# Adding the last expert tile's output with one-hot matmuls instead of an accumulating scatter, plus an earlier context step on the Pool queue

A Trainium2 kernel in raw Bass, reviewed for correctness before it was run.

## The reference

~~~python
import numpy as np
import jax
import jax.numpy as jnp
def _softmax(x, axis=-1):
    return jax.nn.softmax(x, axis=axis)
def _gelu(x):
    return jax.nn.gelu(x, approximate=True)
def _silu(x):
    return jax.nn.silu(x)
def _sigmoid(x):
    return jax.nn.sigmoid(x)
def _layernorm(x, axis=-1, eps=1e-05):
    m = jnp.mean(x, axis=axis, keepdims=True)
    v = jnp.var(x, axis=axis, keepdims=True)
    return (x - m) / jnp.sqrt(v + eps)
def _scatter_add(tgt, idx, src, axis=0):
    return tgt.at[idx].add(src)
def _segment_sum(src, seg, n):
    return jax.ops.segment_sum(src, seg, n)
kernel_name = 'mk_decoder_postln_d1_seqx_r8_076132'
def setup_inputs(seed: int=0):
    np.random.seed(seed)
    _w = jnp.asarray
    def _rec_inputs():
        import jax
        import jax.numpy as jnp
        _rk = jax.random.key(seed)
        x = -0.0003929 + 0.9999 * jax.random.normal(jax.random.fold_in(_rk, 1), (16, 56, 256), jnp.float32)
        _lenS = 56 - jax.random.randint(jax.random.fold_in(_rk, 7), (16,), 0, max(1, 56 // 4) + 1, jnp.int32)
        _lenS2 = 1500 - jax.random.randint(jax.random.fold_in(_rk, 8), (16,), 0, max(1, 1500 // 4) + 1, jnp.int32)
        _ctx_2048P = jax.random.normal(jax.random.fold_in(_rk, 11), (16, 16, 256), jnp.float32)
        _ctx_2048c = jax.random.dirichlet(jax.random.fold_in(_rk, 511), 0.3 * jnp.ones((16,), jnp.float32), (16, 1500))
        _ctx_2048t = jnp.einsum('bsk,bkd->bsd', _ctx_2048c, _ctx_2048P)
        _ctx_2048t = _ctx_2048t * jax.lax.rsqrt(jnp.mean(jnp.square(_ctx_2048t)) + 1e-12) * 0.953939
        ctx_2048 = -0.000514642 + 1.00011 * (_ctx_2048t + 0.3 * jax.random.normal(jax.random.fold_in(_rk, 611), (16, 1500, 256), jnp.float32))
        return (x, ctx_2048)
    x, ctx_2048 = _rec_inputs()
    def _L0_attn_setup():
        import jax, jax.numpy as jnp
        import numpy as np
        EMB = 256
        HEADS = 16
        HEAD_DIM = EMB // HEADS
        MIN_WINDOW = 64
        MAX_WINDOW = 32
        ROPE_BASE = 10000.0
        def _rotate_half(t):
            x1 = t[..., ::2]
            x2 = t[..., 1::2]
            return jnp.stack((-x2, x1), axis=-1).reshape(t.shape)
        def _rope_tables(seq_len, dtype):
            inv_freq = 1.0 / ROPE_BASE ** (jnp.arange(0, HEAD_DIM, 2, dtype=jnp.float32) / HEAD_DIM)
            pos = jnp.arange(seq_len, dtype=jnp.float32)
            freqs = jnp.outer(pos, inv_freq)
            emb = jnp.concatenate([freqs, freqs], axis=-1)
            return (jnp.cos(emb)[None, None].astype(dtype), jnp.sin(emb)[None, None].astype(dtype))
        def _forward(x, w_qkv, w_out, w_c1, w_c2):
            B, S, _ = x.shape
            scale = HEAD_DIM ** (-0.5)
            qkv = x @ w_qkv.T
            qkv = qkv.reshape(B, S, 3, HEADS, HEAD_DIM).transpose(2, 0, 3, 1, 4)
            q, k, v = (qkv[0], qkv[1], qkv[2])
            cos, sin = _rope_tables(S, x.dtype)
            q = q * cos + _rotate_half(q) * sin
            k = k * cos + _rotate_half(k) * sin
            scores = jnp.einsum('bhqd,bhkd->bhqk', q, k) * scale
            var = jnp.var(x.reshape(B, -1), axis=1, ddof=1)
            var_norm = jax.nn.sigmoid(var * 10.0 - 5.0)
            x_mean = x.mean(axis=1)
            hidden = jax.nn.silu(x_mean @ w_c1.T)
            learned = jax.nn.sigmoid(hidden @ w_c2.T)[:, 0]
            complexity = (var_norm + learned) / 2.0
            window_f = MIN_WINDOW + complexity * (MAX_WINDOW - MIN_WINDOW)
            window = window_f.mean().astype(jnp.int32)
            window = jnp.maximum(jnp.minimum(window, S), MIN_WINDOW)
            pos = jnp.arange(S)
            rel = pos[:, None] - pos[None, :]
            keep = (rel >= 0) & (rel < window)
            scores = jnp.where(keep[None, None], scores, -jnp.inf)
            attn = jax.nn.softmax(scores, axis=-1)
            out = jnp.einsum('bhqk,bhkd->bhqd', attn, v)
            out = out.transpose(0, 2, 1, 3).reshape(B, S, EMB)
            return out @ w_out.T
        key = jax.random.key(seed)
        ks = jax.random.split(key, 5)
        B, S = (2, 256)
        x = jax.random.normal(ks[0], (B, S, EMB), dtype=jnp.float32)
        w_qkv = jax.random.normal(ks[1], (3 * EMB, EMB), dtype=jnp.float32) * EMB ** (-0.5)
        w_out = jax.random.normal(ks[2], (EMB, EMB), dtype=jnp.float32) * EMB ** (-0.5)
        w_c1 = jax.random.normal(ks[3], (EMB // 4, EMB), dtype=jnp.float32) * 0.1 * EMB ** (-0.5)
        w_c2 = jax.random.normal(ks[4], (1, EMB // 4), dtype=jnp.float32) * 0.1 * (EMB // 4) ** (-0.5)
        return {'x': x, 'w_qkv': w_qkv, 'w_out': w_out, 'w_c1': w_c1, 'w_c2': w_c2}
    _L0_attn_all = _L0_attn_setup()
    _L0_attn_in = {k: v for k, v in _L0_attn_all.items() if k in ('w_qkv', 'w_out', 'w_c1', 'w_c2')}
    del _L0_attn_all
    def _L0_xattn_setup():
        import jax, jax.numpy as jnp
        import numpy as np
        NUM_HEADS = 16
        def _qdq(x):
            s = jnp.maximum(jnp.max(jnp.abs(x), axis=-1, keepdims=True) / 127.0, 1e-08)
            return jnp.clip(jnp.round(x / s), -127.0, 127.0) * s
        key = jax.random.key(seed)
        ks = jax.random.split(key, 8)
        B, N, M, D = (2, 512, 64, 256)
        w_std = 0.02
        return {'x': jax.random.normal(ks[0], (B, N, D), jnp.float32), 'cond': jax.random.normal(ks[1], (B, M, D), jnp.float32), 'wq': jax.random.normal(ks[2], (D, D), jnp.float32) * w_std, 'bq': jax.random.normal(ks[3], (D,), jnp.float32) * w_std, 'wkv': jax.random.normal(ks[4], (2 * D, D), jnp.float32) * w_std, 'bkv': jax.random.normal(ks[5], (2 * D,), jnp.float32) * w_std, 'wp': jax.random.normal(ks[6], (D, D), jnp.float32) * w_std, 'bp': jax.random.normal(ks[7], (D,), jnp.float32) * w_std}
    _L0_xattn_all = _L0_xattn_setup()
    _L0_xattn_in = {k: v for k, v in _L0_xattn_all.items() if k in ('wq', 'bq', 'wkv', 'bkv', 'wp', 'bp')}
    del _L0_xattn_all
    def _L0_ffn_setup():
        import jax, jax.numpy as jnp
        import numpy as np
        B, S, D, F, E, K = (2, 256, 256, 1024, 8, 2)
        key = jax.random.key(seed)
        k0, k1, k2, k3 = jax.random.split(key, 4)
        scale = lambda k, shape, fan_in: jax.random.normal(k, shape, jnp.float32) * fan_in ** (-0.5)
        return {'inputs': jax.random.normal(k0, (B, S, D), jnp.float32), 'gate_w': scale(k1, (D, E), D), 'gate_b': jnp.zeros((E,), jnp.float32), 'w1': scale(k2, (E, D, F), D), 'b1': jnp.zeros((E, F), jnp.float32), 'w2': scale(k3, (E, F, D), F), 'b2': jnp.zeros((E, D), jnp.float32)}
    _L0_ffn_all = _L0_ffn_setup()
    _L0_ffn_in = {k: v for k, v in _L0_ffn_all.items() if k in ('gate_w', 'gate_b', 'w1', 'b1', 'w2', 'b2')}
    del _L0_ffn_all
    return {'x': x, 'ctx_2048': ctx_2048, 'L0_attn_w_qkv': _L0_attn_in['w_qkv'], 'L0_attn_w_out': _L0_attn_in['w_out'], 'L0_attn_w_c1': _L0_attn_in['w_c1'], 'L0_attn_w_c2': _L0_attn_in['w_c2'], 'L0_xattn_wq': _L0_xattn_in['wq'], 'L0_xattn_bq': _L0_xattn_in['bq'], 'L0_xattn_wkv': _L0_xattn_in['wkv'], 'L0_xattn_bkv': _L0_xattn_in['bkv'], 'L0_xattn_wp': _L0_xattn_in['wp'], 'L0_xattn_bp': _L0_xattn_in['bp'], 'L0_ffn_gate_w': _L0_ffn_in['gate_w'], 'L0_ffn_gate_b': _L0_ffn_in['gate_b'], 'L0_ffn_w1': _L0_ffn_in['w1'], 'L0_ffn_b1': _L0_ffn_in['b1'], 'L0_ffn_w2': _L0_ffn_in['w2'], 'L0_ffn_b2': _L0_ffn_in['b2']}
def reference(x, ctx_2048, L0_attn_w_qkv, L0_attn_w_out, L0_attn_w_c1, L0_attn_w_c2, L0_xattn_wq, L0_xattn_bq, L0_xattn_wkv, L0_xattn_bkv, L0_xattn_wp, L0_xattn_bp, L0_ffn_gate_w, L0_ffn_gate_b, L0_ffn_w1, L0_ffn_b1, L0_ffn_w2, L0_ffn_b2):
    import jax
    import jax.numpy as jnp
    def _L0_attn_ref(x, w_qkv, w_out, w_c1, w_c2):
        import jax, jax.numpy as jnp
        import numpy as np
        EMB = 256
        HEADS = 16
        HEAD_DIM = EMB // HEADS
        MIN_WINDOW = 64
        MAX_WINDOW = 32
        ROPE_BASE = 10000.0
        def _rotate_half(t):
            x1 = t[..., ::2]
            x2 = t[..., 1::2]
            return jnp.stack((-x2, x1), axis=-1).reshape(t.shape)
        def _rope_tables(seq_len, dtype):
            inv_freq = 1.0 / ROPE_BASE ** (jnp.arange(0, HEAD_DIM, 2, dtype=jnp.float32) / HEAD_DIM)
            pos = jnp.arange(seq_len, dtype=jnp.float32)
            freqs = jnp.outer(pos, inv_freq)
            emb = jnp.concatenate([freqs, freqs], axis=-1)
            return (jnp.cos(emb)[None, None].astype(dtype), jnp.sin(emb)[None, None].astype(dtype))
        def _forward(x, w_qkv, w_out, w_c1, w_c2):
            B, S, _ = x.shape
            scale = HEAD_DIM ** (-0.5)
            qkv = x @ w_qkv.T
            qkv = qkv.reshape(B, S, 3, HEADS, HEAD_DIM).transpose(2, 0, 3, 1, 4)
            q, k, v = (qkv[0], qkv[1], qkv[2])
            cos, sin = _rope_tables(S, x.dtype)
            q = q * cos + _rotate_half(q) * sin
            k = k * cos + _rotate_half(k) * sin
            scores = jnp.einsum('bhqd,bhkd->bhqk', q, k) * scale
            var = jnp.var(x.reshape(B, -1), axis=1, ddof=1)
            var_norm = jax.nn.sigmoid(var * 10.0 - 5.0)
            x_mean = x.mean(axis=1)
            hidden = jax.nn.silu(x_mean @ w_c1.T)
            learned = jax.nn.sigmoid(hidden @ w_c2.T)[:, 0]
            complexity = (var_norm + learned) / 2.0
            window_f = MIN_WINDOW + complexity * (MAX_WINDOW - MIN_WINDOW)
            window = window_f.mean().astype(jnp.int32)
            window = jnp.maximum(jnp.minimum(window, S), MIN_WINDOW)
            pos = jnp.arange(S)
            rel = pos[:, None] - pos[None, :]
            keep = (rel >= 0) & (rel < window)
            scores = jnp.where(keep[None, None], scores, -jnp.inf)
            attn = jax.nn.softmax(scores, axis=-1)
            out = jnp.einsum('bhqk,bhkd->bhqd', attn, v)
            out = out.transpose(0, 2, 1, 3).reshape(B, S, EMB)
            return out @ w_out.T
        return _forward(x, w_qkv, w_out, w_c1, w_c2)
    def _L0_xattn_ref(x, cond, wq, bq, wkv, bkv, wp, bp):
        import jax, jax.numpy as jnp
        import numpy as np
        NUM_HEADS = 16
        def _qdq(x):
            s = jnp.maximum(jnp.max(jnp.abs(x), axis=-1, keepdims=True) / 127.0, 1e-08)
            return jnp.clip(jnp.round(x / s), -127.0, 127.0) * s
        B, N, C = x.shape
        M = cond.shape[1]
        H = NUM_HEADS
        Dh = C // H
        q = _qdq(x) @ _qdq(wq).T + bq
        kv = cond @ wkv.T + bkv
        k, v = jnp.split(kv, 2, axis=-1)
        q = q.reshape(B, N, H, Dh)
        k = k.reshape(B, M, H, Dh)
        v = v.reshape(B, M, H, Dh)
        scale = 1.0 / np.sqrt(Dh)
        attn = jax.nn.softmax(jnp.einsum('bnhd,bmhd->bhnm', q, k) * scale, axis=-1)
        o = jnp.einsum('bhnm,bmhd->bnhd', attn, v).reshape(B, N, C)
        out = _qdq(o) @ _qdq(wp).T + bp
        return out
    def _L0_ffn_ref(inputs, gate_w, gate_b, w1, b1, w2, b2):
        import jax, jax.numpy as jnp
        import numpy as np
        B, S, D, F, E, K = (2, 256, 256, 1024, 8, 2)
        x = inputs.reshape(-1, inputs.shape[-1])
        n = x.shape[0]
        gate_probs = jax.nn.softmax(x @ gate_w + gate_b, axis=-1)
        weights, selected = jax.lax.top_k(gate_probs, K)
        weights = weights / jnp.sum(weights, axis=-1, keepdims=True)
        comb = jnp.zeros((n, E), x.dtype).at[jnp.arange(n)[:, None], selected].set(weights)
        h = jax.nn.gelu(jnp.einsum('nd,edf->enf', x, w1) + b1[:, None, :])
        expert_out = jnp.einsum('enf,efd->end', h, w2) + b2[:, None, :]
        out = jnp.einsum('ne,end->nd', comb, expert_out)
        return out.reshape(inputs.shape[:-1] + (out.shape[-1],))
    x = _layernorm(x + _L0_attn_ref(x, L0_attn_w_qkv, L0_attn_w_out, L0_attn_w_c1, L0_attn_w_c2), axis=-1)
    x = _layernorm(x + _L0_xattn_ref(x, ctx_2048, L0_xattn_wq, L0_xattn_bq, L0_xattn_wkv, L0_xattn_bkv, L0_xattn_wp, L0_xattn_bp), axis=-1)
    x = _layernorm(x + _L0_ffn_ref(x, L0_ffn_gate_w, L0_ffn_gate_b, L0_ffn_w1, L0_ffn_b1, L0_ffn_w2, L0_ffn_b2), axis=-1)
    return x
_drawn_inputs = setup_inputs
def setup_inputs(seed=0):
    import zlib
    import numpy as np
    out = dict(_drawn_inputs(seed))
    spreads = {'L0_ffn_gate_b': (0.0, 0.1), 'L0_ffn_b1': (0.0, 0.1), 'L0_ffn_b2': (0.0, 0.1)}
    factors = {'L0_xattn_wq': 4.407, 'L0_xattn_bq': 157.537}
    for name, (base, spread) in spreads.items():
        noise = np.random.default_rng([zlib.crc32(name.encode()), seed]).standard_normal(out[name].shape)
        drawn = base * np.exp(spread * noise) if base else spread * noise
        out[name] = jnp.asarray(drawn.astype(out[name].dtype))
    for name, factor in factors.items():
        out[name] = (out[name] * factor).astype(out[name].dtype)
    return out
~~~

## The kernel before

This version passed the check below.

Parts that the change does not touch are left out, as marked.

~~~python
from contextlib import ExitStack
import math
import numpy as np
import concourse.bass as bass
from concourse import mybir
ALU = mybir.AluOpType
ACT = mybir.ActivationFunctionType
AX = mybir.AxisListType
F32 = mybir.dt.float32
F32R = mybir.dt.float32r
BF16 = mybir.dt.bfloat16
F16 = mybir.dt.float16
U32 = mybir.dt.uint32
I32 = mybir.dt.int32
B, S, D = 16, 56, 256
M = 1500
H, DH = 16, 16
E, F = 8, 1024
P = 128
CH = D // P
SP = 64
TILES = B * SP // P
HG = P // DH
PD = 2 * DH
KS = 3 * PD
KA = KS + 2
PAIRS = H // 2
QW = 2 * S
VW = DH + 1
CHUNKS, MC = 3, 500
MT = 125
TPC = MC // MT
UNITS = 4 * CHUNKS
FT = F // P
A_STEPS = 15
GT = 2 * B * S // P + E - 1
REGION = B * S // P
XT = E * REGION + GT - 2 * B * S // P
DUMP = XT * P
ROUTE = 14
EARLY = 5
XW = D + 4
EPS = 1e-5
ROUND = 12582912.0
SHIFT = 4096.0
MASKED = -1e30
BANK_S = 0
BANK_T = 3
BANK_O = 5
BANK_KV = 6
XG_BANK, H_BANK = 0, 1
Y_BANKS = (6, 5)
BANK_A = 7
W_BANKS = ((BANK_S + 1, BANK_S + 2), (BANK_T, BANK_T + 1))
def decoder_layer(nc, x_tok, x_T, ctx_T, w_qkv_T, w_out_T, wq, bq_row, w_kv_T, bk_col, bv_row, wp, bp_row,
                  gate_w, gate_b_row, w1, b1, w2, b2, rope_cos, rope_sin, head_mask, pair_mask, causal, ident, iota_row, sel,
                  before, valid, dump, iota_tiles, out):
    with ExitStack() as ctx:
        def sb(name, shape, dt=F32):
            return ctx.enter_context(nc.sbuf_tensor(name, shape, dt))[:]
        def sem(name):
            return ctx.enter_context(nc.semaphore(name))
        ps = ctx.enter_context(nc.psum_tensor("ps", [P, 8, 512], F32))
# ... lines 64 to 124 left out
        def sb(name, shape, dt=F32):
            return attention.enter_context(nc.sbuf_tensor(name, shape, dt))[:]
# ... lines 127 to 202 left out
        w_int = [spare[:, 256 * n:256 * n + 256].bitcast(BF16).rearrange("p (c n) -> p c n", c=CH) for n in (8, 9)]
        w_diag = [spare[:, 256 * n:256 * n + 256].rearrange("p (c n) -> p c n", c=CH) for n in (10, 11)]
        before32 = staging[:, CH * 2 * D:CH * 2 * D + P]
        w_am = sm[:, 0:CH, 0:2]
        w_s = sm[:, CH:2 * CH, 0:2]
        w_rs = sm[:, 2 * CH:3 * CH, 0:2]
        attention.close()
        sb = whole
        w2_sb = sb("w2_sb", [P, E, FT, D])
        sb("to_keys", [P, 496])
        w1_sb = sb("w1_sb", [P, 2, CH, F])
        xg = sb("xg", [P, 2, XW])
        xgT = sb("xgT", [P, 2, CH, P])
        y_sb = sb("y_sb", [P, 2, D])
        sb("to_values", [P, 6392])
        b2_all = sb("b2_all", [P, E, D])
        hT = sb("hT", [P, 2, FT, P])
        g_b2 = sb("g_b2", [P, 4, D])
        kv_in = sem("kv_in")
        dec_in = sem("dec_in")
        small_in = sem("small_in")
        w_nat_in = sem("w_nat_in")
        x_in = sem("x_in")
        ctx_in = [sem(f"ctx_in{k}") for k in range(2)]
        out_done = sem("out_done")
        set_dve = sem("set_dve")
        set_pe = sem("set_pe")
        set_act = sem("set_act")
        set_pool = sem("set_pool")
        ctx_hi_done = sem("ctx_hi_done")
        ctx_lo_done = sem("ctx_lo_done")
        unit_done = sem("unit_done")
        k_hi_done = sem("k_hi_done")
        unit_out = sem("unit_out")
        s_done = sem("s_done")
        max_done = sem("max_done")
        s_part = sem("s_part")
# ... lines 240 to 306 left out
        b_rstd_done = sem("b_rstd_done")
        b_x2_done = sem("b_x2_done")
        b_x2_kept = sem("b_x2_kept")
        b_tx2_done = sem("b_tx2_done")
        b_x2T_done = sem("b_x2T_done")
        b_gate_done = sem("b_gate_done")
        b_lg_done = sem("b_lg_done")
        p_dve = sem("p_dve")
        p_pe = sem("p_pe")
        p_pool = sem("p_pool")
        count_early = sem("count_early")
        w2_in = sem("w2_in")
        w2_ahead = sem("w2_ahead")
        route = sem("route")
        w1_in = [sem(f"w1_in{i}") for i in range(2)]
        xs_zeroed = sem("xs_zeroed")
        sums_set = sem("sums_set")
        sums_last = sem("sums_last")
        tail_set = sem("tail_set")
        spare_zeroed = sem("spare_zeroed")
        scattered = sem("scattered")
        scattered_last = sem("scattered_last")
        xg_in = [sem(f"xg_in{i}") for i in range(2)]
        b1_in = sem("b1_in")
        b2_in = sem("b2_in")
        added = sem("added")
        gate_step = sem("gate_step")
        gate_done = sem("gate_done")
        row_read = sem("row_read")
        tx_done = sem("tx_done")
        xgT_done = sem("xgT_done")
        m1_done = sem("m1_done")
        b1_out = sem("b1_out")
        gelu_done = sem("gelu_done")
        m2_done = sem("m2_done")
        y_ready = sem("y_ready")
        sum_in = [sem(f"sum_in{q}") for q in range(TILES // 2)]
        f_mean = sem("f_mean")
# ... lines 345 to 349 left out
        k_dram = nc.dram_tensor("k_dram", (CH + 1, P, 2, MC), F16).ap()
        xs = nc.dram_tensor("xs", (DUMP + 2 * TILES * P, XW), F32).ap()
        sums = nc.dram_tensor("sums", ((TILES + 1) * P, D), F32).ap()
# ... lines 353 to 355 left out
        FOR_KV = [(wkv_raw, w_kv_T), (bk_sb[:], bk_col), (bv_b[:], bv_row)]
        FOR_DEC = [(wqkv_sb[:], w_qkv_T), (cos_sb[:], rope_cos), (sin_sb[:], rope_sin), (id32[:], ident),
                   (hmask[:], head_mask), (pmask[:], pair_mask), (causal_sb[:], causal), (wout_sb[:], w_out_T)]
        SMALL = [(bq_b[:], bq_row), (bp_b[:], bp_row), (gw_sb[:], gate_w),
                 (gb_b[:], gate_b_row), (sel_sb[:], sel), (before32, before), (valid_sb[:], valid),
                 (dump_sb[:], dump), (iota_t[:], iota_tiles), (iota8[:], iota_row)]
        KEYS, VALUES = (0, 1), (2, 3)
        FIRST_UNITS = {0: (1,), 2: (2,), 4: (3, 4), 9: (5, 6), 12: (7,), 13: (8,)}
        W_GRID, W_INT, W_SCALED = (2, 10), (6, 17), 17
        UNIT = ((0, 0), (0, 2), (0, 1), (0, 3), (1, 2), (1, 0), (2, 0), (1, 3), (1, 1), (2, 2), (2, 3), (2, 1))
        KEY_UNITS = [u for u in range(UNITS) if UNIT[u][1] in KEYS]
        C_FREE = (9 - UNITS, 0, 4)
# ... lines 368 to 377 left out
        B_SLOTS = {5: 1, 6: 2, 9: 3, 10: 4, 11: 5, 13: 6, 14: 7, 15: 8}
        B_TAILS = {2: 0, 9: 3}
        B_TAILS_BEHIND = {2: 1, 8: 2}
        B_SLOTS_LAST = {4: 1, 5: 2, 8: 4, 9: 5, 10: 6, 11: 7, 12: 8}
        B_TAILS_LAST = {2: 0, 6: 2, 7: 3}
        B_TAILS_BEHIND_LAST = {2: 1}
        A_AT = {s: s - 1 for s in range(1, 6)} | {8: 5, 9: 6, 10: 8} | {s: s - 2 for s in range(11, 2 + A_STEPS)}
        A_AT_ACT = {s: k for s, k in A_AT.items() if k not in (4, 9)} | {6: 4, 12: 9}
        A_AT_DVE = {s: k for s, k in A_AT.items() if k not in (5, 6, 8)} | {7: 5}
# ... lines 387 to 389 left out
        def _(dve):
            V = nc.vector
# ... lines 392 to 550 left out
            def b_step(k, t):
# ... lines 552 to 559 left out
                elif k == 6:
# ... lines 561 to 572 left out
                    for i in range(2):
                        V.tensor_scalar(r_sel[:, i], iota8[:], r_idxf[:, i:i + 1], valid_sb[:], ALU.is_equal, ALU.mult).then_inc(route, 1)
                    dve.wait_ge(route, n + 6)
                    V.tensor_tensor(oh16[:], r_sel[:, 0], r_sel[:, 1], ALU.add).then_inc(route, 1)
# ... lines 577 to 623 left out
            def row_tails():
                dve.wait_ge(set_pool, 16)
                V.tensor_reduce(p_back[:, 0:1], before16[:], AX.X, ALU.add).then_inc(tail_set, 1)
                dve.wait_ge(tail_set, 1)
                V.tensor_scalar(p_back[:, 1:2], p_back[:, 0:1], -1.0, float(P), ALU.mult, ALU.add).then_inc(tail_set, 1)
                V.tensor_scalar(p_back[:, 2:3], p_back[:, 0:1], -1.0, float((TILES + 1) * P - 1), ALU.mult, ALU.add).then_inc(tail_set, 1)
                dve.wait_ge(tail_set, 3)
                V.tensor_scalar(rows_all[:, :, D], iota_t[:, 0:TILES], float(P), p_back[:, 1:2], ALU.mult, ALU.add).then_inc(tail_set, 1)
                V.tensor_copy(rows_all[:, :, D + 3], zeros[:, 0:TILES]).then_inc(tail_set, 1)
            n = [0]
# ... lines 634 to 769 left out
            V.tensor_scalar(bq_b[:], bq_b[:], DH ** -0.5, None, ALU.mult).then_inc(set_dve, 1)
            V.tensor_scalar(base8[:], iota8[:], float(REGION * P), None, ALU.mult).then_inc(set_dve, 1)
            dve.wait_ge(set_dve, W_SCALED)
            unit_step(0, 0, 6)
# ... lines 774 to 793 left out
            def gate(g):
                row, q = xg[:, g % 2], g % 4
                one = slice(q, q + 1)
                if g == EARLY:
                    dve.wait_ge(p_dve, at["late tiles known"])
                V.scalar_tensor_tensor(g_num[:, one], row[:, D + 2:D + 3], e_sum[:, g:g + 1], row[:, D + 1:D + 2],
                                       ALU.is_equal, ALU.max).then_inc(gate_step, 1)
                V.tensor_scalar(g_den[:, one], row[:, D + 1:D + 2], 1.0, None, ALU.add).then_inc(gate_step, 1)
                V.tensor_scalar(g_spare[:, one], row[:, D:D + 1], 0.5, p_back[:, 2:3], ALU.is_lt, ALU.mult).then_inc(gate_step, 1)
# ... lines 803 to 807 left out
            def y_step(g):
# ... lines 809 to 817 left out
                if g > 1:
                    dve.wait_ge(added, 16 * (g - 1))
                V.scalar_tensor_tensor(y_sb[:, g % 2], ps[:, Y_BANKS[g % 2], 0:D], g_gate[:, q:q + 1], g_b2[:, q],
                                       ALU.mult, ALU.add).then_inc(y_ready, 1)
            last = TILES - 1
            xgT_step(0)
# ... lines 824 to 831 left out
            b_tail(2, last)
            b_tail(3, last)
            xgT_step(2)
            gate(2)
            y_step(1)
            b_step(5, last)
            b_step(6, last)
            dve.wait_ge(p_pe, TILES + 1)
            b_step(7, last)
            xgT_step(3)
            gate(3)
            late_table()
            y_step(2)
            for g in range(3, GT):
                if g + 1 < GT:
                    xgT_step(g + 1)
                    gate(g + 1)
                y_step(g)
            def normalise(q):
                dve.wait_ge(f_rstd, q + 1)
                for t in (2 * q, 2 * q + 1):
                    V.tensor_scalar(o_all[:, t], acc[:, t], mv8[:, t, 0:1], sm[:, 5, t:t + 1],
                                    ALU.subtract, ALU.mult).then_inc(f_out[q], 1)
            for q in range(TILES // 2):
                two = slice(2 * q, 2 * q + 2)
                dve.wait_ge(sum_in[q], 16)
                for t in (2 * q, 2 * q + 1):
                    V.bn_stats(st8[:, t], acc[:, t]).then_inc(f_stat, 1)
                for t in (2 * q, 2 * q + 1):
                    dve.wait_ge(f_stat, 2 * q + t + 1)
                    V.bn_aggr(mv8[:, t], st8[:, t]).then_inc(f_stat, 1)
                dve.wait_ge(f_stat, 4 * q + 4)
                V.tensor_scalar(sm[:, 4, two], mv8[:, two, 1], EPS, None, ALU.add).then_inc(f_var, 1)
                if q % 2 == 0:
                    V.tensor_scalar(sm[:, 6, two], mv8[:, two, 0], -1.0, None, ALU.mult).then_inc(f_mean, 1)
                if q == 2:
                    normalise(1)
            normalise(3)
        @block.sync
        def _(sp):
            for dst, src in FOR_KV:
                sp.dma_start(dst, src[:]).then_inc(kv_in, 16)
            def load_x(t, first=False):
                if not first:
                    sp.wait_ge(a_y_done, t)
# ... lines 877 to 918 left out
            def keep_x2(t, kept):
                sp.wait_ge(b_x2_kept, kept)
                sp.dma_start(sums_tiles[bass.ds(t, 1)].rearrange("a p n -> (a p) n"),
                             acc[:, bass.ds(t, 1)].rearrange("p a n -> p (a n)")).then_inc(sums_set, 16)
            def two_batches(it, first=False, last=False):
                for j in range(2):
# ... lines 925 to 957 left out
            def load_xg(g):
                rows = bass.ds(sp.value_load(r_tab[0:1, g:g + 1], min_val=0, max_val=XT - 1), 1)
                if g >= 2:
                    sp.wait_ge(row_read, g - 1)
                sp.dma_start(xg[:, g % 2], xs_tiles[rows].rearrange("a p n -> (a p) n")).then_inc(xg_in[g % 2], 16)
            sp.wait_ge(st_done, CHUNKS * PAIRS * (B - 1))
            sp.wait_ge(p_dve, at["early tiles known"])
            sp.wait_ge(scattered, 16 * 2 * (TILES - 1))
            load_xg(0)
            load_xg(1)
            load_w1(0)
            load_w1(1)
            sp.wait_ge(pv_done, PAIRS * (B - 1))
            sp.wait_ge(qbd_done, 2 * B)
            sp.dma_start(b2_all[:], b2.unsqueeze(0).to_broadcast([P, E, D])).then_inc(b2_in, 16)
            for g in range(2, EARLY):
                load_xg(g)
                load_w1(g)
            sp.wait_ge(b_x2_kept, TILES)
            sp.dma_start(sums_tiles[TILES - 1], acc[:, TILES - 1]).then_inc(sums_last, 16)
            sp.wait_ge(p_dve, at["late tiles known"])
            sp.wait_ge(spare_zeroed, 16)
            sp.wait_ge(scattered_last, 16 * 2)
            for g in range(EARLY, GT):
                load_xg(g)
                load_w1(g)
            sp.wait_ge(added, 16 * GT)
            for q in range(TILES // 2):
                sp.dma_start(acc[:, 2 * q:2 * q + 2], sums_tiles[2 * q:2 * q + 2].rearrange("t p n -> p t n")).then_inc(sum_in[q], 16)
            out_rows = out.rearrange("(t j) p n -> j p t n", j=2)
            for q in range(TILES // 2):
                two = slice(2 * q, 2 * q + 2)
                sp.wait_ge(f_out[q], 2)
                for j in range(2):
                    sp.dma_start(out_rows[j, :, two], o_all[SP * j:SP * j + S, two]).then_inc(out_done, 16)
            sp.wait_ge(out_done, 16 * TILES)
        @block.gpsimd
        def _(pool):
            nc.gpsimd.memset(ones[:], 1.0).then_inc(set_pool, 1)
            nc.gpsimd.memset(neg_half[:], -0.5).then_inc(set_pool, 1)
            nc.gpsimd.memset(a_vb[:], 0.0).then_inc(set_pool, 1)
            nc.gpsimd.memset(ones16[:], 1.0).then_inc(set_pool, 1)
            nc.gpsimd.memset(zeros[:], 0.0).then_inc(set_pool, 1)
            nc.gpsimd.memset(ohsum[:], 0.0).then_inc(set_pool, 1)
            nc.gpsimd.memset(euler[:], math.e).then_inc(set_pool, 1)
# ... lines 1003 to 1009 left out
            nc.gpsimd.memset(v_sb[:, 0, :, :, DH:VW], 1.0).then_inc(set_pool, 1)
            def ctx_lo_step(b, j, c, first=False):
                if not first:
                    pool.wait_ge(unit_done, UNITS * b + C_FREE[c])
# ... lines 1014 to 1035 left out
            def qbd_step(t, j, h, first=False):
# ... lines 1037 to 1040 left out
                nc.gpsimd.tensor_tensor(
                    qbd[0:KS, j, 4 * h:4 * h + 4],
                    q_st[:, 4 * h:4 * h + 4, SP * j:SP * j + S].unsqueeze(2).to_broadcast([KS, 4, 2, S]),
                    pmask[:].unsqueeze(1).unsqueeze(3).to_broadcast([KS, 4, 2, S]), ALU.mult).then_inc(qbd_done, 1)
            ctx_lo_step(0, 0, 1, True)
            pool.wait_ge(dec_in, 16 * len(FOR_DEC))
            nc.gpsimd.tensor_copy(id16[:], id32[:]).then_inc(set_pool, 1)
            nc.gpsimd.tensor_copy(id_f16[:], id32[:, 0:QW]).then_inc(set_pool, 1)
            kbd_step(0, (1,))
            pool.wait_ge(small_in, 16 * len(SMALL))
            nc.gpsimd.tensor_copy(before16[:], before32).then_inc(set_pool, 1)
            ctx_lo_step(0, 0, 2)
            rstd_step(0)
            qbd_step(0, 0, 0, True)
            ctx_lo_step(1, 1, 0)
            qbd_step(0, 0, 1, True)
            for h in range(2):
# ... lines 1058 to 1060 left out
            def iteration(it, t_before):
                ctx_lo_step(2 * it + 1, 1, 1)
                if it > 1:
                    scatter(it - 2)
                if it > 0:
                    pool.wait_ge(b_oq_done, it)
                kbd_step(it + 1)
                ctx_lo_step(2 * it + 1, 1, 2)
                ctx_lo_step(2 * it + 2, 0, 0)
                if t_before is not None:
                    b_rstd_step(t_before)
                ctx_lo_step(2 * it + 2, 0, 1)
                rstd_step(it + 1)
                ctx_lo_step(2 * it + 2, 0, 2)
                qbd_step(it + 1, 0, 0)
                ctx_lo_step(2 * it + 3, 1, 0)
                qbd_step(it + 1, 0, 1)
                for h in range(2):
# ... lines 1079 to 1086 left out
                pool.wait_ge(b_x2_kept, t + 1)
                for k in range(2):
                    nc.gpsimd.indirect_dma_start(
                        out=xs, out_offset=bass.IndirectOffsetOnAxis(ap=slot_scatter[:, t, k:k + 1], axis=0),
                        in_=rows_all[:, t], in_offset=None).then_inc(scattered if t < TILES - 1 else scattered_last, 16)
            def add(g):
                pool.wait_ge(row_read, g + 1)
                pool.wait_ge(y_ready, g + 1)
                if g > 0:
                    pool.wait_ge(added, 16 * g)
                nc.gpsimd.indirect_dma_start(
                    out=sums, out_offset=bass.IndirectOffsetOnAxis(ap=g_token[:, g % 4:g % 4 + 1], axis=0),
                    in_=y_sb[:, g % 2], in_offset=None, compute_op=ALU.add).then_inc(added, 16)
            iteration(0, None)
            for it in range(1, TILES - 1):
                iteration(it, it - 1)
            ctx_lo_step(B - 1, 1, 1)
            scatter(TILES - 3)
            pool.wait_ge(a_qlo_done, 2 * TILES)
            pool.wait_ge(a_x1_kept, TILES)
            for e in range(E // 2):
                nc.gpsimd.dma_start(w2_sb[:, e], w2[e]).then_inc(w2_ahead, 16)
            ctx_lo_step(B - 1, 1, 2)
            b_rstd_step(TILES - 2)
            scatter(TILES - 2)
            pool.wait_ge(sums_set, 16 * TILES)
            add(0)
            b_rstd_step(TILES - 1)
            add(1)
            scatter(TILES - 1)
            pool.wait_ge(sums_last, 16)
            for g in range(2, GT):
                add(g)
            for q in range(TILES // 2):
                two = slice(2 * q, 2 * q + 2)
                pool.wait_ge(f_var, q + 1)
                nc.gpsimd.tensor_tensor(sm[:, 5, two], sm[:, 4, two], neg_half[:, 0:2], ALU.pow).then_inc(f_rstd, 1)
        @block.scalar
        def _(act):
            def copy(dst, src):
                return nc.scalar.copy(dst, src)
            def weights_step(n):
                act.wait_ge(set_pe, 2 * n + 2)
                copy((wqqT, wpqT)[n][:], ps[:, W_BANKS[n][0]].bitcast(BF16)[:, 0:CH * D].rearrange("p (c n) -> p c n", c=CH)).then_inc(set_act, 1)
                act.wait_ge(set_pe, 2 * n + 3)
                copy((swq_b, swp_b)[n][:], ps[:, W_BANKS[n][1], 0:D]).then_inc(set_act, 1)
            def k_hi_step(b, u):
                c, g = UNIT[u]
                i = key_place(b % 2, c, g)
                if key_turn(b, c, g) > 0:
                    act.wait_ge(k_in[i], 48 * key_turn(b, c, g))
                act.wait_ge(unit_done, UNITS * b + u + 1)
                nc.scalar.activation(k_two[:, i, 0], ps[:, BANK_KV, 0:MC], ACT.Identity,
                                     bias=bk_sb[:, g:g + 1]).then_inc(k_hi_done, 1)
            def v_step(b, par, u):
                c, g = UNIT[u]
                m = TPC * c + 2 * (g - 2)
                act.wait_ge(unit_done, UNITS * b + u + 1)
                copy(v_sb[0:MT, par, m:m + 2, :, 0:DH],
                     ps[0:MT, BANK_KV].rearrange("p (t h d) -> p t h d", t=2, h=H)).then_inc(unit_out, 1)
            def units(b_next, par, us):
# ... lines 1148 to 1152 left out
            def row_step(b, par, p):
                act.wait_ge(row_done, PAIRS * b + p + 1)
                copy(qbd[KS:KA, par, p].rearrange("p h s -> p (h s)"),
                     ps[KS:KA, BANK_T + CHUNKS * p % 2, TPC * QW:TPC * QW + S].bitcast(F16)).then_inc(row_out, 1)
            def exp_step(b, p, g):
                n = CHUNKS * p + g
                act.wait_ge(st_done, CHUNKS * PAIRS * b + n + 1)
                nc.scalar.activation(pT[0:MT, (PAIRS * b + p) % 3, TPC * g:TPC * g + TPC],
                                     ps[0:MT, BANK_T + n % 2, 0:TPC * QW].rearrange("p (t n) -> p t n", t=TPC),
                                     ACT.Exp).then_inc(exp_done, 1)
            def oT_step(b, half):
                act.wait_ge(pv_done, PAIRS * b + 4 * half + 4)
                copy(oT_sb[:, b % 2, 4 * half:4 * half + 4], ps[:, BANK_O, 0:4 * QW].rearrange("p (c n) -> p c n", c=4)).then_inc(oT_done, 1)
            def a_step(k, t):
                if k == 1:
                    act.wait_ge(a_v_done, t + 1)
                    for j in range(2):
                        for hp in range(2):
                            src = ps[SP * j:SP * j + SP, BANK_A, 0:D].rearrange("p (r h d) -> p r h d", r=PAIRS, h=2)
                            copy(a_vb[SP * hp:SP * hp + SP, :, j, DH * hp:DH * hp + DH], src[:, :, hp]).then_inc(a_vb_done, 1)
                elif k == 2:
                    act.wait_ge(a_tqk_done, t + 1)
                    copy(a_qkT, ps[:, home(k, t)].rearrange("p (c n) -> p c n", c=4)).then_inc(a_qkT_done, 1)
                elif k == 4:
                    act.wait_ge(a_sub_done, t + 1)
                    nc.scalar.activation(a_p, a_p, ACT.Exp).then_inc(a_exp_done, 1)
                elif k in (5, 6):
                    act.wait_ge(a_tp_done, 2 * t + k - 4)
                    copy(a_pT[:, 4 * (k - 5):4 * (k - 5) + 4], ps[:, home(k, t)].rearrange("p (c n) -> p c n", c=4)).then_inc(a_pT_done, 1)
                elif k == 8:
                    act.wait_ge(a_to_done, t + 1)
                    copy(a_oT, ps[:, BANK_A, 0:D].rearrange("p (c n) -> p c n", c=CH)).then_inc(a_oT_done, 1)
                elif k == 9:
                    act.wait_ge(a_x1_done, t + 1)
                    copy(x1_all[:, bass.ds(t, 1)].rearrange("p a n -> p (a n)"), a_x1).then_inc(a_x1_kept, 1)
                elif k == 11:
                    act.wait_ge(a_txq_done, t + 1)
                    copy(a_xqT[:], ps[:, BANK_A].bitcast(BF16)[:, 0:D].rearrange("p (c n) -> p c n", c=CH)).then_inc(a_xqT_done, 1)
                elif k in (13, 14):
                    h = k - 13
                    act.wait_ge(a_tq_done, 2 * t + h + 1)
                    copy(q_st[:, 4 * h:4 * h + 4], ps[0:KS, BANK_A].rearrange("p (r n) -> p r n", r=4)).then_inc(a_qhi_done, 1)
            def b_step(k, t):
                if k == 1:
                    act.wait_ge(b_toq_done, t + 1)
                    copy(b_oqT, ps[:, BANK_A].bitcast(BF16)[:, 0:D].rearrange("p (c n) -> p c n", c=CH)).then_inc(b_oqT_done, 1)
                elif k == 4:
                    act.wait_ge(b_tx2_done, t + 1)
                    copy(b_x2T, ps[:, BANK_A, 0:D].rearrange("p (c n) -> p c n", c=CH)).then_inc(b_x2T_done, 1)
                    copy(acc[:, bass.ds(t, 1)].rearrange("p a n -> p (a n)"), b_x2).then_inc(b_x2_kept, 1)
            def first_exp(half):
                hs = slice(HG * half, HG * half + HG)
                p = a_p.rearrange("p (h s) -> p h s", h=H)[:, hs]
                act.wait_ge((h0_sub, a_sub_done)[half], 1)
                nc.scalar.activation(p, p, ACT.Exp).then_inc((h0_exp, a_exp_done)[half], 1)
            def batch(b, j, t_next, units_on, t_before):
                for slot in range(1, PAIRS + 1):
# ... lines 1210 to 1232 left out
                    if even:
                        units(b + 1, 1 - j, us[1:])
            act.wait_ge(set_pool, 2)
            nc.scalar.activation(warm[:], neg_half[:, 0:1], ACT.Exp)
            act.wait_ge(kv_in, 16 * len(FOR_KV))
            units(0, 0, (0,))
            for k in range(A_STEPS):
# ... lines 1240 to 1250 left out
            weights_step(1)
            copy(b1_col[:].rearrange("p e f -> p (e f)"), ps[:, W_BANKS[1][1], D:D + E * FT]).then_inc(b1_out, 1)
            units(0, 0, (9,))
            batch(0, 0, 1, True, None)
# ... lines 1255 to 1261 left out
            oT_step(B - 1, 1)
            act.wait_ge(b1_out, 1)
            nc.scalar.activation(warm[:], b1_col[:, 0, 0:1], ACT.Gelu_apprx_tanh)
            def gelu_half(g, i):
                par = g % 2
                if i == 0:
                    act.wait_ge(p_dve, at["early tiles known"] if g < EARLY else at["late tiles known"])
                e = act.value_load(e_tab[0:1, g:g + 1], min_val=0, max_val=E - 1)
                if g >= 2:
                    act.wait_ge(m2_done, g - 1)
                act.wait_ge(m1_done, 2 * g + i + 1)
                for q in range(4):
                    last = nc.scalar.activation(hT[:, par, 4 * i + q], ps[:, H_BANK + 2 * par + i, P * q:P * q + P],
                                                ACT.Gelu_apprx_tanh,
                                                bias=b1_col[:, bass.ds(e, 1), 4 * i + q:4 * i + q + 1].rearrange("p a n -> p (a n)"))
                last.then_inc(gelu_done, 1)
            gelu_half(0, 0)
            gelu_half(0, 1)
            b_step(1, TILES - 1)
            gelu_half(1, 0)
            gelu_half(1, 1)
            b_step(4, TILES - 1)
            for g in range(2, GT):
                gelu_half(g, 0)
                gelu_half(g, 1)
            for q in (0, 2):
                act.wait_ge(f_mean, q // 2 + 1)
                act.wait_ge(f_rstd, q + 1)
                for t in (2 * q, 2 * q + 1):
                    nc.scalar.activation(o_all[:, t], acc[:, t], ACT.Identity, bias=sm[:, 6, t:t + 1]).then_inc(f_centre, 1)
                for t in (2 * q, 2 * q + 1):
                    act.wait_ge(f_centre, t + 1 - q)
                    nc.scalar.activation(o_all[:, t], o_all[:, t], ACT.Copy, scale=sm[:, 5, t:t + 1]).then_inc(f_out[q], 1)
        @block.tensor
        def _(pe):
            mm = nc.tensor.matmul
            def transpose(dst, src, n):
                return nc.tensor.transpose(dst, src, (id16 if src.dtype == BF16 else id32)[0:n, 0:n])
            def weights_step(n):
                pe.wait_ge(set_pool, 15)
                if n == 1:
                    pe.wait_ge(set_act, 2)
# ... lines 1304 to 1310 left out
                if n == 1:
                    pe.wait_ge(b1_in, 16)
                    transpose(ps[:, W_BANKS[1][1], D:D + E * FT], b1_nat[:], E * FT)
                mm(ps[:, W_BANKS[n][1], 0:D], ones[:], w_diag[n].rearrange("p c n -> p (c n)"), start=True, stop=True).then_inc(set_pe, 1)
            SPLIT = ((0, 0), (0, 1), (1, 0))
            def unit(b, j, u, first=False):
# ... lines 1317 to 1322 left out
                if g < 2:
                    for i, (x, w) in enumerate(SPLIT):
                        for k in range(CH):
                            last = mm(ps[:, BANK_KV, 0:MC], ws[w][:, k, P * g:P * g + P], cs[x][:, place, k, :],
                                      start=(i == 0 and k == 0), stop=(i == 2 and k == CH - 1))
                else:
                    for m in range(2):
                        a = MT * (2 * (g - 2) + m)
                        for i, (x, w) in enumerate(SPLIT):
                            for k in range(CH):
                                last = mm(ps[0:MT, BANK_KV, D * m:D * m + D], cs[x][:, place, k, a:a + MT], ws[w][:, k, D:2 * D],
                                          start=(i == 0 and k == 0), stop=(i == 2 and k == CH - 1))
                last.then_inc(unit_done, 1)
            def scores(b, j, p, first=False):
# ... lines 1337 to 1345 left out
                for c in range(CHUNKS):
                    last = mm(ps[0:QW, BANK_S + c, 0:MC], qbd[0:KS, j, p].rearrange("p h s -> p (h s)"),
                              k_st[0:KS, j, p, MC * c:MC * c + MC], start=True, stop=True)
                last.then_inc(s_done, 1)
# ... lines 1350 to 1405 left out
            def a_step(k, t, first=False):
                A = ps[:, home(k, t)]
# ... lines 1408 to 1481 left out
            def b_step(k, t, beside=False):
                A = ps[:, BANK_A]
# ... lines 1484 to 1526 left out
            def batch(b, j, t_next, units_on, t_before):
                for slot in range(1, PAIRS + 1):
# ... lines 1529 to 1557 left out
                    else:
# ... lines 1559 to 1567 left out
                        if t_next is None and PAIRS * j + slot == 11:
                            mm(ps[:, BANK_KV, 0:E], ones16[:], oh16[:], start=True, stop=False)
                            mm(ps[:, BANK_KV, 0:E], ones16[:], ohsum[:], start=False, stop=True).then_inc(count_early, 1)
                    scores_T(b, j, p, 2)
            pe.wait_ge(set_dve, 2)
# ... lines 1573 to 1599 left out
            def tx(g):
# ... lines 1601 to 1605 left out
                for c in range(CH):
                    last = transpose(ps[:, XG_BANK, P * c:P * c + P], xg[:, g % 2, P * c:P * c + P], P)
                last.then_inc(tx_done, 1)
            def m1_half(g, i):
# ... lines 1610 to 1614 left out
                for q in range(4):
                    f = 4 * i + q
                    for c in range(CH):
                        last = mm(ps[:, H_BANK + 2 * par + i, P * q:P * q + P],
                                  w1_sb[:, par, c, P * f:P * f + P], xgT[:, par, c],
                                  start=(c == 0), stop=(c == CH - 1))
# ... lines 1621 to 1624 left out
            def m2(g):
# ... lines 1626 to 1631 left out
                if g >= 2:
                    pe.wait_ge(y_ready, g - 1)
                for f in range(FT):
                    if f % 4 == 0:
                        pe.wait_ge(gelu_done, 2 * g + f // 4 + 1)
                    last = mm(ps[:, Y_BANKS[g % 2], 0:D], hT[:, g % 2, f],
                              w2_sb[:, bass.ds(e, 1), f].rearrange("p a n -> p (a n)"), start=(f == 0), stop=(f == FT - 1))
                last.then_inc(m2_done, 1)
# ... lines 1640 to 1653 left out
            m2(1)
            b_step(4, last_tile)
            m1_half(2, 0)
            b_step(5, last_tile)
            m1_half(2, 1)
            b_step(7, last_tile)
            mm(ps[:, BANK_A, E:2 * E], ones16[:], oh16[:], start=True, stop=False)
            mm(ps[:, BANK_A, E:2 * E], ones16[:], ohsum[:], start=False, stop=True).then_inc(p_pe, 1)
            tx(3)
            m2(2)
            m1(3)
            tx(4)
            m2(3)
            m1(4)
            pe.wait_ge(p_dve, at["late tiles known"])
            for g in range(EARLY, GT):
                tx(g)
                m2(g - 1)
                m1(g)
            m2(GT - 1)
def dump_rows():
    row, tile, choice = np.ogrid[0:P, 0:TILES, 0:2]
    return np.where(row % SP < S, 0, DUMP + (choice * TILES + tile) * P + row).astype(np.float32)
def tables():
    pos = (np.arange(P) % SP).astype(np.float32)
    inv = (1.0 / 10000.0 ** (np.arange(0, DH, 2, dtype=np.float32) / DH)).astype(np.float32)
    freqs = np.outer(pos, inv).astype(np.float32)
    emb = np.concatenate([freqs, freqs], axis=-1)
    cos, sin = np.cos(emb).astype(np.float32), np.sin(emb).astype(np.float32)
    sin_pair = np.stack([-sin[:, 0::2], sin[:, 1::2]], axis=1)
    head = (np.arange(P)[:, None] // DH == np.arange(HG)[None, :]).astype(np.float32) * np.float32(DH ** -0.5)
    pair = (np.arange(KS)[:, None] % PD // DH == np.arange(2)[None, :]).astype(np.float32)
    causal = np.where(np.arange(SP)[None, :] <= (np.arange(P) % SP)[:, None], 0.0, MASKED).astype(np.float32)
    return {"rope_cos": cos, "rope_sin": np.ascontiguousarray(sin_pair), "head_mask": head, "pair_mask": pair, "causal": causal,
            "ident": np.eye(P, dtype=np.float32), "sel": np.tile(np.eye(32, dtype=np.float32), (P // 32, 1)),
            "before": np.triu(np.ones((P, P), np.float32), 1),
            "valid": (np.arange(P) % SP < S).astype(np.float32).reshape(P, 1), "dump": dump_rows(),
            "iota_tiles": np.ascontiguousarray(np.broadcast_to(np.arange(GT, dtype=np.float32), (P, GT))),
            "iota_row": np.ascontiguousarray(np.broadcast_to(np.arange(E, dtype=np.float32), (P, E)))}
def kernel(x, ctx_2048, L0_attn_w_qkv, L0_attn_w_out, L0_attn_w_c1, L0_attn_w_c2, L0_xattn_wq, L0_xattn_bq,
# ... lines 1694 to 1720 left out
    args = {k: nc.dram_tensor(k, v.shape, mybir.dt.from_np(v.dtype), kind="ExternalInput").ap() for k, v in arrays.items()}
    out = nc.dram_tensor("out", (B, S, D), F32, kind="ExternalOutput").ap()
# ... lines 1723 to 1726 left out
~~~

## The change

The last of the 21 expert tiles no longer goes through the accumulating indirect DMA. TensorE builds a row of token numbers once, VectorE compares it with the token column of the last gathered tile to make one-hot matrices, and eight matmuls place that tile's output rows in PSUM token order. VectorE then adds PSUM to the sums read back from DRAM, so the read-back waits for one scatter fewer. On the Pool queue the last context low-part step moves ahead of the first half of the `w2` load, so it is not held up behind those waits and DMAs.

~~~diff
--- before.py
+++ after.py
@@ -217,8 +217,10 @@
         sb("to_values", [P, 6392])
         b2_all = sb("b2_all", [P, E, D])
         hT = sb("hT", [P, 2, FT, P])
         g_b2 = sb("g_b2", [P, 4, D])
+        token_row = sb("token_row", [P, P])
+        token_hot = sb("token_hot", [P, TILES, P])
         kv_in = sem("kv_in")
         dec_in = sem("dec_in")
         small_in = sem("small_in")
         w_nat_in = sem("w_nat_in")
@@ -321,8 +323,13 @@
         w1_in = [sem(f"w1_in{i}") for i in range(2)]
         xs_zeroed = sem("xs_zeroed")
         sums_set = sem("sums_set")
         sums_last = sem("sums_last")
+        row_made = sem("row_made")
+        row_kept = sem("row_kept")
+        hot_made = sem("hot_made")
+        hot_done = sem("hot_done")
+        f_sum = sem("f_sum")
         tail_set = sem("tail_set")
         spare_zeroed = sem("spare_zeroed")
         scattered = sem("scattered")
         scattered_last = sem("scattered_last")
@@ -846,16 +853,25 @@
                 if g + 1 < GT:
                     xgT_step(g + 1)
                     gate(g + 1)
                 y_step(g)
+                if g == GT - 2:
+                    dve.wait_ge(row_kept, 1)
+                    for t in range(TILES):
+                        V.tensor_scalar(token_hot[:, t], token_row[:], float(P * t + 1), xg[:, (GT - 1) % 2, D:D + 1],
+                                        ALU.add, ALU.is_equal).then_inc(hot_made, 1)
             def normalise(q):
                 dve.wait_ge(f_rstd, q + 1)
                 for t in (2 * q, 2 * q + 1):
                     V.tensor_scalar(o_all[:, t], acc[:, t], mv8[:, t, 0:1], sm[:, 5, t:t + 1],
                                     ALU.subtract, ALU.mult).then_inc(f_out[q], 1)
             for q in range(TILES // 2):
                 two = slice(2 * q, 2 * q + 2)
                 dve.wait_ge(sum_in[q], 16)
+                dve.wait_ge(hot_done, 2 * q + 2)
+                V.tensor_tensor(acc[:, two], ps[:, H_BANK + q].rearrange("p (t n) -> p t n", t=2), acc[:, two],
+                                ALU.add).then_inc(f_sum, 1)
+                dve.wait_ge(f_sum, q + 1)
                 for t in (2 * q, 2 * q + 1):
                     V.bn_stats(st8[:, t], acc[:, t]).then_inc(f_stat, 1)
                 for t in (2 * q, 2 * q + 1):
                     dve.wait_ge(f_stat, 2 * q + t + 1)
@@ -980,9 +996,9 @@
             sp.wait_ge(scattered_last, 16 * 2)
             for g in range(EARLY, GT):
                 load_xg(g)
                 load_w1(g)
-            sp.wait_ge(added, 16 * GT)
+            sp.wait_ge(added, 16 * (GT - 1))
             for q in range(TILES // 2):
                 sp.dma_start(acc[:, 2 * q:2 * q + 2], sums_tiles[2 * q:2 * q + 2].rearrange("t p n -> p t n")).then_inc(sum_in[q], 16)
             out_rows = out.rearrange("(t j) p n -> j p t n", j=2)
             for q in range(TILES // 2):
@@ -1101,22 +1117,22 @@
             for it in range(1, TILES - 1):
                 iteration(it, it - 1)
             ctx_lo_step(B - 1, 1, 1)
             scatter(TILES - 3)
+            ctx_lo_step(B - 1, 1, 2)
             pool.wait_ge(a_qlo_done, 2 * TILES)
             pool.wait_ge(a_x1_kept, TILES)
             for e in range(E // 2):
                 nc.gpsimd.dma_start(w2_sb[:, e], w2[e]).then_inc(w2_ahead, 16)
-            ctx_lo_step(B - 1, 1, 2)
             b_rstd_step(TILES - 2)
             scatter(TILES - 2)
             pool.wait_ge(sums_set, 16 * TILES)
             add(0)
             b_rstd_step(TILES - 1)
             add(1)
             scatter(TILES - 1)
             pool.wait_ge(sums_last, 16)
-            for g in range(2, GT):
+            for g in range(2, GT - 1):
                 add(g)
             for q in range(TILES // 2):
                 two = slice(2 * q, 2 * q + 2)
                 pool.wait_ge(f_var, q + 1)
@@ -1281,8 +1297,11 @@
             gelu_half(1, 0)
             gelu_half(1, 1)
             b_step(4, TILES - 1)
             for g in range(2, GT):
+                if g == EARLY:
+                    act.wait_ge(row_made, 1)
+                    copy(token_row[:], ps[:, BANK_O, 0:P]).then_inc(row_kept, 1)
                 gelu_half(g, 0)
                 gelu_half(g, 1)
             for q in (0, 2):
                 act.wait_ge(f_mean, q // 2 + 1)
@@ -1668,10 +1687,18 @@
             pe.wait_ge(p_dve, at["late tiles known"])
             for g in range(EARLY, GT):
                 tx(g)
                 m2(g - 1)
+                if g == EARLY:
+                    pe.wait_ge(y_ready, EARLY - 1)
+                    mm(ps[:, BANK_O, 0:P], ones16[:], before16[:], start=True, stop=True).then_inc(row_made, 1)
                 m1(g)
             m2(GT - 1)
+            pe.wait_ge(y_ready, GT)
+            for t in range(TILES):
+                pe.wait_ge(hot_made, t + 1)
+                mm(ps[:, H_BANK + t // 2, D * (t % 2):D * (t % 2) + D], token_hot[:, t], y_sb[:, (GT - 1) % 2],
+                   start=True, stop=True).then_inc(hot_done, 1)
 def dump_rows():
     row, tile, choice = np.ogrid[0:P, 0:TILES, 0:2]
     return np.where(row % SP < S, 0, DUMP + (choice * TILES + tile) * P + row).astype(np.float32)
 def tables():
~~~

## The check

The check is the build for the chip, then a run in the instruction-level simulator with its race detector on. The run must end, and the outputs must be finite and agree with the reference within bounds. The ways it can end:

A. it passes
B. a data race: two accesses to the same memory (SBUF, PSUM or DRAM) that nothing orders, a PSUM bank conflict among them
C. a semaphore race: a wait that different increments can meet, or an increment or clear that is not ordered with a wait and can change what the wait sees
D. deadlock or hang: instructions wait on each other for ever, whether the build finds the cycle, the simulator stops, or the run times out
E. NaN or inf turns up in an output or on the way
F. wrong values: finite, but they differ from the reference by more than the check allows
G. a read of memory that was never written or still holds another tile's data, or an access out of bounds
H. the build refuses the kernel: no space, an operand or instruction that the hardware rules do not allow, or a check of the builder such as low-precision accumulation
I. the chip stops the program with an error

## The review, before the run

Constants: GT = 21, TILES = 8, EARLY = 5. The last tile is g = 20, which uses `xg[:, 0]`, `y_sb[:, 0]` and Y bank 6.

**BANK_O (5), also the Y bank for odd g.** This is the tightest reuse.
- Before the `ones16`/`before16` matmul, the bank was last written by m2(3) and read by y_step(3). `pe.wait_ge(y_ready, EARLY - 1)` waits for 4, which is y_step(3).
- The next writer is m2(5). Its f = 0 wait is `gelu_done` >= 11, given by gelu_half(5, 0). ACT issues that after `copy(token_row[:], ...)`, so the bank has been read. The kernel already relies on ACT order in this way, since only the last of four activations increments `gelu_done`.
- Meanwhile m1(5) writes banks 3 and 4, and y_step(4) reads bank 6. There is no clash.

**Deadlock at EARLY.** ACT waits for `row_made`. PE gives it after m2(4) and y_step(3), and both need only gelu up to tile 4. There is no cycle.

**H banks 1 to 4.** The final matmuls follow m2(20), which waited for `gelu_done` 42, so every gelu read is over. Two `start=True` groups share a bank in disjoint columns. Each is one matmul, and per the Trainium skill's PSUM page the flag clears bits and not data, so the first half survives. m1 already packs four groups per bank. DVE reads bank 1+q after `hot_done` >= 2q+2, when PE is on later banks only.

**token_hot.** `before` is strictly upper triangular, so column n sums to n and `token_row` holds n, exact in bf16 products with fp32 sums. `p_back[:, 1]` is -(127-p)+128 = p+1, so column D holds P·t+p+1. The comparison `token_row + (P*t + 1) == xg[D]` matches it. Empty rows hold 0 and match nothing. All values are integers below 1025. The immediate-then-pointer form already appears in `g_spare`.

**xg[:, 0].** At g = GT-2, DVE has already run xgT_step(20) and gate(20), and gate(20) reads this tile. No later load overwrites it.

**y_sb.** y_step(20) waits for `added` >= 304, which is adds 0 to 18. The pending add(19) reads the other slot. PE waits for `y_ready` >= 21.

**added.** Pool now runs adds 0 to 19, for a total of 320. SP waits for 16·20 = 320. Each add waits for its predecessor, so no other increments can meet the wait early.

**acc.** `sum_in[q]` orders the DMA before the add, and `f_sum` orders the add before bn_stats. ACT's later reads follow through `f_var`, `f_rstd` and `f_mean`. The add has one PSUM input and one SBUF input, with shapes [P, 2, 256].

**Non-finite rows.** The matmul contracts over all 128 rows, so a NaN in an unused row would now spread through 0·NaN. The declaration of `xs_zeroed`, the visible wait on `spare_zeroed` and the zero fill of column D+3 indicate whole zeroed rows. Gate denominators are at least 1, so y there should be finite. The fill itself is not shown.

**Pool reorder.** ctx_lo_step(15, 1, 2) waits for `unit_done` >= 184, which needs context pieces already issued and not w2. Moving it up removes no guard from the w2 DMAs, which keep `a_qlo_done` and `a_x1_kept`.

**SBUF overlay.** The new tensors take 4608 B after about 136128 B of expert buffers, on memory the attention phase has left. `token_row` is written after "late tiles known" and `token_hot` much later, downstream of the last tile's attention and routing. Whether the space fits depends on hidden allocations. The 25568 B of `to_values` padding suggests the attention phase is the larger user.

**Semaphores.** Five are added. The visible and omitted declarations suggest roughly 150, under the 256 on the core, of which some are reserved.

**Least trusted:** what the new tail of the overlay covers, since the attention allocations are left out. The unseen zero fill of unused rows comes next.

Chances: A 83%, B 5%, C 1%, D 2%, E 3%, F 2%, G 1%, H 3%, I 0%.

Forecast: A

## The result

The version passed the check.

## An earlier try

An earlier version of this change failed with a data race:

~~~text
PsumBankConflict: PSUM bank conflict (core 0): PE WRITE(ps) and the earlier DVE READ(ps) both use PSUM bank 5, partitions 0-31, and nothing orders them: the earlier instruction is DVE instruction #1128 and engine PE is only synchronized with DVE instructions through #1120. Two engines may not access one 2048-byte PSUM bank within the same 32-partition quadrant at the same time, reads included and whether or not their bytes overlap (here partitions 0-127 on DVE and 0-127 on PE): the bank is one single-ported RAM per partition and the hardware does not arbitrate. On trn2 the NEFF runs to completion and NRT reports TRAINIUM_NC_ERROR_TYPE_PSUM_COLLISION (NRT_EXEC_COMPLETED_WITH_ERR, code 1004), a colliding read can return corrupted data and a colliding Activation or DVE write is mostly dropped; measured for every pairing of a PE write, an Activation read or write and a DVE read or write in one block, clean across quadrants and across banks. Order the two with a semaphore wait, or put them on different banks. (neuron-cc's scheduler fences such pairs, in a pass concourse does not run; Tile serializes the accesses to each PSUM bank.)
[cut]
~~~

From that version to this one:

~~~diff
--- before.py
+++ after.py
@@ -1292,19 +1292,19 @@
                                                 bias=b1_col[:, bass.ds(e, 1), 4 * i + q:4 * i + q + 1].rearrange("p a n -> p (a n)"))
                 last.then_inc(gelu_done, 1)
             gelu_half(0, 0)
             gelu_half(0, 1)
             b_step(1, TILES - 1)
             gelu_half(1, 0)
             gelu_half(1, 1)
             b_step(4, TILES - 1)
             for g in range(2, GT):
-                if g == EARLY + 1:
+                if g == EARLY:
                     act.wait_ge(row_made, 1)
                     copy(token_row[:], ps[:, BANK_O, 0:P]).then_inc(row_kept, 1)
                 gelu_half(g, 0)
                 gelu_half(g, 1)
             for q in (0, 2):
                 act.wait_ge(f_mean, q // 2 + 1)
                 act.wait_ge(f_rstd, q + 1)
                 for t in (2 * q, 2 * q + 1):
                     nc.scalar.activation(o_all[:, t], acc[:, t], ACT.Identity, bias=sm[:, 6, t:t + 1]).then_inc(f_centre, 1)
@@ -1679,22 +1679,24 @@
             mm(ps[:, BANK_A, E:2 * E], ones16[:], oh16[:], start=True, stop=False)
             mm(ps[:, BANK_A, E:2 * E], ones16[:], ohsum[:], start=False, stop=True).then_inc(p_pe, 1)
             tx(3)
             m2(2)
             m1(3)
             tx(4)
             m2(3)
             m1(4)
             pe.wait_ge(p_dve, at["late tiles known"])
-            mm(ps[:, BANK_O, 0:P], ones16[:], before16[:], start=True, stop=True).then_inc(row_made, 1)
             for g in range(EARLY, GT):
                 tx(g)
                 m2(g - 1)
+                if g == EARLY:
+                    pe.wait_ge(y_ready, EARLY - 1)
+                    mm(ps[:, BANK_O, 0:P], ones16[:], before16[:], start=True, stop=True).then_inc(row_made, 1)
                 m1(g)
             m2(GT - 1)
             pe.wait_ge(y_ready, GT)
             for t in range(TILES):
                 pe.wait_ge(hot_made, t + 1)
                 mm(ps[:, H_BANK + t // 2, D * (t % 2):D * (t % 2) + D], token_hot[:, t], y_sb[:, (GT - 1) % 2],
                    start=True, stop=True).then_inc(hot_done, 1)
 def dump_rows():
     row, tile, choice = np.ogrid[0:P, 0:TILES, 0:2]
~~~

## Which parts matter

Each of these was run through the same check:

- the change without its part at lines 858 to 984 (from `for t in (2 * q, 2 * q + 1):`) of the kernel before: deadlocked ("DeadlockException: Deadlock detected! / simulate(): machine quiescent with 21 timeline(s) still parked — deadlock: /   core 0 I-19825: parked on DeviceAcquire { device: Engine { engine: Pool, component: WAIT_STAGE }, role: OTHER, parts: DeviceParts { mask: 65535, mode: 0 } }")
- the change without its part at lines 1285 to 1674 (from `gelu_half(g, 0)`) of the kernel before: deadlocked ("DeadlockException: Deadlock detected! / simulate(): machine quiescent with 17 timeline(s) still parked — deadlock: /   core 0 I-19816: parked on DeviceAcquire { device: Engine { engine: Pool, component: WAIT_STAGE }, role: OTHER, parts: DeviceParts { mask: 65535, mode: 0 } }")

## Why

**Bank 5 before the token-row matmul.** `BANK_O` is 5, which is also the Y bank of odd tiles. In PE's code order the last write to it before the new matmul is m2(3), and y_step(3) on DVE reads that result. m2(3) itself waits for `y_ready` 2, and m2(4) waits for 3. Neither covers y_step(3), whose increment is the fourth. The line that orders the pair is `pe.wait_ge(y_ready, EARLY - 1)`, which waits for 4.

The earlier try decides this point. It issued the matmul straight after the wait for "late tiles known", with no `y_ready` wait. The tool reported a PE write against an earlier DVE read in bank 5 that nothing orders. By the waits above, y_step(3) is the odd-tile reader left uncovered; matching it to the instruction number in the report is an inference. Moving the matmul behind m2(4) without the wait would, on the printed waits, still leave 3 against 4 (not run).

**Bank 5 after the matmul.** The next PE writer is m2(5). It first waits for `gelu_done` 2·5+0+1 = 11, which gelu_half(5, 0) gives. ACT issues that after `copy(token_row[:], ps[:, BANK_O, 0:P])`, because the copy sits at `if g == EARLY:`. In the earlier try the copy stood at `EARLY + 1`, behind both halves of tile 5, so m2(5) could have passed it. The two repairs were made together, and the report shown names only the first hazard.

**Counts of `added`.** Pool now runs adds 0 to 19, so the semaphore ends at 320, and SP waits for `16 * (GT - 1)` = 320. The run without the part at lines 858 to 984 restores the old wait for 336 and also drops DVE's PSUM add. It deadlocked. SP's wait stands before its `sum_in` loads, DVE's final loop waits for `sum_in`, and Pool's tail waits for `f_var` from DVE. The twenty-first add is no longer in Pool's code, so nothing can meet SP's wait.

**The token-row handshake.** The run without the part at lines 1285 to 1674 drops the row matmul, its copy and the eight final matmuls. DVE's `dve.wait_ge(row_kept, 1)` stands before its final loop and then has no producer, so that loop never gives `f_var`. This run also deadlocked. Both runs show that the parts belong together; they do not test each memory ordering.

**Final matmuls.** m2(20) has waited for `gelu_done` 42 in full, so ACT has finished with banks 1 to 4. `pe.wait_ge(y_ready, GT)` covers `y_sb[:, 0]`, and `hot_made` covers each one-hot matrix. DVE waits for `hot_done` 2q+2 before it reads bank 1+q, and PE is then on later banks only.

**Numbers.** The matmul with `before16` gives n in column n. `p_back[:, 1]` is p+1, so column D holds P·t+p+1, and `token_row + (P*t + 1)` meets it exactly. Without the +1 each row that the last tile contributes would land one token row late (not run).

**Pool reorder.** The moved step waits for `unit_done` 12·15+4 = 184. Those are the first four units of batch 15, all on piece 0, which the last `iteration` already prepared. The `w2` DMAs keep their two waits.

**Not settled.** No run isolates the Pool reorder. What the two new buffers overlay, and how unused rows are zeroed, lie in lines left out; only the pass speaks for them.

## On a chip

The pass shows no run on a chip and no timing, so whether the change saves time is open. Two `start=True` matmuls sharing each of banks 1 to 4 rest on the PSUM page of the Trainium skill, which reports as measured on trn2 that the flag clears written-bits and leaves data alone.

## The review in hindsight

The review was right, and the step that decided it was the bank 5 trace: "`pe.wait_ge(y_ready, EARLY - 1)` waits for 4, which is y_step(3)". The earlier try lacked exactly that wait and failed with a bank conflict in that bank. The review also closed the other side of the same bank by placing the ACT copy before gelu_half(5, 0), the second place the earlier try differed.

Its count of 320 for `added` is consistent with the run in which the old wait of 336 deadlocked. Its least trusted place was the overlay under the new buffers. That could not be checked from the printed lines, and no separate run touches it.

One small gap: the review did not say that m2(4)'s own wait reaches only 3. On the printed waits, that figure shows why the matmul's position after m2(4) is not enough and the explicit wait is needed.

## What to carry to other kernels

When a one-off matmul borrows a PSUM bank that a rotation already uses, count the semaphore value that covers the bank's last reader and compare it with the waits PE has already made. Then find the bank's next writer and check that at least one of its waits cannot be met until the borrowed result has been read. When a trip is removed from a producer loop, revisit every wait on its total in the same change: if no other increment makes up the count, the old total is never met, and a lowered wait no longer covers what the removed trip ordered.
